# Deeper expert pipeline: larger slot ring, three-deep up/gelu buffers, and the second routing plan spread over slots

A Trainium2 kernel in raw Bass, reviewed for correctness before it was run.

## The reference

~~~python
import numpy as np
import jax
import jax.numpy as jnp
def _softmax(x, axis=-1):
    return jax.nn.softmax(x, axis=axis)
def _gelu(x):
    return jax.nn.gelu(x, approximate=True)
def _silu(x):
    return jax.nn.silu(x)
def _sigmoid(x):
    return jax.nn.sigmoid(x)
def _layernorm(x, axis=-1, eps=1e-05):
    m = jnp.mean(x, axis=axis, keepdims=True)
    v = jnp.var(x, axis=axis, keepdims=True)
    return (x - m) / jnp.sqrt(v + eps)
def _scatter_add(tgt, idx, src, axis=0):
    return tgt.at[idx].add(src)
def _segment_sum(src, seg, n):
    return jax.ops.segment_sum(src, seg, n)
kernel_name = 'mk_flamingo_gated_d1_seqx_r8_e5e71d'
def setup_inputs(seed: int=0):
    np.random.seed(seed)
    _w = jnp.asarray
    def _rec_inputs():
        import jax
        import jax.numpy as jnp
        _rk = jax.random.key(seed)
        x = 2.818e-05 + 1 * jax.random.normal(jax.random.fold_in(_rk, 1), (32, 128, 128), jnp.float32)
        _lenS = 128 - jax.random.randint(jax.random.fold_in(_rk, 7), (32,), 0, max(1, 128 // 4) + 1, jnp.int32)
        _lenS2 = 128 - jax.random.randint(jax.random.fold_in(_rk, 8), (32,), 0, max(1, 128 // 4) + 1, jnp.int32)
        _ctx_2048P = jax.random.normal(jax.random.fold_in(_rk, 11), (32, 16, 256), jnp.float32)
        _ctx_2048c = jax.random.dirichlet(jax.random.fold_in(_rk, 511), 0.3 * jnp.ones((16,), jnp.float32), (32, 128))
        _ctx_2048t = jnp.einsum('bsk,bkd->bsd', _ctx_2048c, _ctx_2048P)
        _ctx_2048t = _ctx_2048t * jax.lax.rsqrt(jnp.mean(jnp.square(_ctx_2048t)) + 1e-12) * 0.953939
        ctx_2048 = -0.000125008 + 0.999885 * (_ctx_2048t + 0.3 * jax.random.normal(jax.random.fold_in(_rk, 611), (32, 128, 256), jnp.float32))
        _validS = jnp.arange(128)[None, :] < _lenS[:, None]
        _validS2 = jnp.arange(128)[None, :] < _lenS2[:, None]
        _causal = jnp.tril(jnp.ones((128, 128), dtype=bool))
        mask_BxS2_fk1 = jnp.where(jnp.broadcast_to(_validS2[:, :], (32, 128)), 1.0, 0.0).astype(jnp.float32)
        _g = jax.random.normal(jax.random.fold_in(_rk, 9001), (2, 1), jnp.float32)
        _g = jnp.sign(_g) * jnp.maximum(jnp.abs(_g), 1.0) + (_g == 0) * 1.0
        g_xattn = _g[0]
        g_ffn = _g[1]
        return (x, ctx_2048, mask_BxS2_fk1, g_xattn, g_ffn)
    x, ctx_2048, mask_BxS2_fk1, g_xattn, g_ffn = _rec_inputs()
    def _L0_xattn_setup():
        import jax, jax.numpy as jnp
        import numpy as np
        B, S, T = (32, 64, 64)
        SRC_SIZE, TGT_SIZE, OUT_SIZE, NUM_HEAD = (256, 128, 128, 8)
        HEAD_DIM = OUT_SIZE // NUM_HEAD
        key = jax.random.key(seed)
        ks = jax.random.split(key, 12)
        src = jax.random.normal(ks[0], (B, S, SRC_SIZE), dtype=jnp.float32)
        tgt = jax.random.normal(ks[1], (B, T, TGT_SIZE), dtype=jnp.float32)
        src_mask = (jax.random.uniform(ks[2], (B, S)) > 0.3).astype(jnp.float32)
        src_mask = src_mask.at[:, 0].set(1.0)
        tgt_mask = (jax.random.uniform(ks[3], (B, T)) > 0.3).astype(jnp.float32)
        tgt_mask = tgt_mask.at[:, 0].set(1.0)
        def lin(k, out_f, in_f):
            return jax.random.normal(k, (out_f, in_f), dtype=jnp.float32) / np.sqrt(in_f)
        W_src = lin(ks[4], 2 * OUT_SIZE, SRC_SIZE)
        b_src = jnp.zeros((2 * OUT_SIZE,), jnp.float32)
        W_tgt = lin(ks[5], OUT_SIZE, TGT_SIZE)
        b_tgt = jnp.zeros((OUT_SIZE,), jnp.float32)
        W_out = lin(ks[6], OUT_SIZE, OUT_SIZE + TGT_SIZE)
        b_out = jnp.zeros((OUT_SIZE,), jnp.float32)
        return {'src': src, 'tgt': tgt, 'src_mask': src_mask, 'tgt_mask': tgt_mask, 'W_src': W_src, 'b_src': b_src, 'W_tgt': W_tgt, 'b_tgt': b_tgt, 'W_out': W_out, 'b_out': b_out}
    _L0_xattn_all = _L0_xattn_setup()
    _L0_xattn_in = {k: v for k, v in _L0_xattn_all.items() if k in ('W_src', 'b_src', 'W_tgt', 'b_tgt', 'W_out', 'b_out')}
    del _L0_xattn_all
    def _L0_ffn_setup():
        import jax, jax.numpy as jnp
        import numpy as np
        B, S, D, H, E = (2, 256, 128, 512, 8)
        key = jax.random.key(seed)
        k0, k1, k2, k3 = jax.random.split(key, 4)
        x = jax.random.normal(k0, (B, S, D), dtype=jnp.float32)
        router_w = jax.random.normal(k1, (E, D), dtype=jnp.float32) * 0.02
        w1 = jax.random.normal(k2, (E, D, H), dtype=jnp.float32) * 0.02
        w2 = jax.random.normal(k3, (E, H, D), dtype=jnp.float32) * 0.02
        return {'x': x, 'router_w': router_w, 'w1': w1, 'w2': w2}
    _L0_ffn_all = _L0_ffn_setup()
    _L0_ffn_in = {k: v for k, v in _L0_ffn_all.items() if k in ('router_w', 'w1', 'w2')}
    del _L0_ffn_all
    return {'x': x, 'ctx_2048': ctx_2048, 'mask_BxS2_fk1': mask_BxS2_fk1, 'g_xattn': g_xattn, 'g_ffn': g_ffn, 'L0_xattn_W_src': _L0_xattn_in['W_src'], 'L0_xattn_b_src': _L0_xattn_in['b_src'], 'L0_xattn_W_tgt': _L0_xattn_in['W_tgt'], 'L0_xattn_b_tgt': _L0_xattn_in['b_tgt'], 'L0_xattn_W_out': _L0_xattn_in['W_out'], 'L0_xattn_b_out': _L0_xattn_in['b_out'], 'L0_ffn_router_w': _L0_ffn_in['router_w'], 'L0_ffn_w1': _L0_ffn_in['w1'], 'L0_ffn_w2': _L0_ffn_in['w2']}
def reference(x, ctx_2048, mask_BxS2_fk1, g_xattn, g_ffn, L0_xattn_W_src, L0_xattn_b_src, L0_xattn_W_tgt, L0_xattn_b_tgt, L0_xattn_W_out, L0_xattn_b_out, L0_ffn_router_w, L0_ffn_w1, L0_ffn_w2):
    import jax
    import jax.numpy as jnp
    def _L0_xattn_ref(src, tgt, src_mask, tgt_mask, W_src, b_src, W_tgt, b_tgt, W_out, b_out):
        import jax, jax.numpy as jnp
        import numpy as np
        B, S, T = (32, 64, 64)
        SRC_SIZE, TGT_SIZE, OUT_SIZE, NUM_HEAD = (256, 128, 128, 8)
        HEAD_DIM = OUT_SIZE // NUM_HEAD
        b, s, _ = src.shape
        t = tgt.shape[1]
        src_trans = jnp.einsum('bsf,of->bso', src, W_src) + b_src
        tgt_trans = jnp.einsum('btf,of->bto', tgt, W_tgt) + b_tgt
        src_trans = src_trans * src_mask[:, :, None]
        tgt_trans = tgt_trans * tgt_mask[:, :, None]
        src_key, src_val = jnp.split(src_trans, 2, axis=2)
        k = src_key.reshape(b, s, NUM_HEAD, HEAD_DIM)
        v = src_val.reshape(b, s, NUM_HEAD, HEAD_DIM)
        q = tgt_trans.reshape(b, t, NUM_HEAD, HEAD_DIM)
        scores = jnp.einsum('bthd,bshd->bhts', q, k) / np.sqrt(HEAD_DIM)
        scores = jnp.where(src_mask[:, None, None, :] == 0, -jnp.inf, scores)
        attn = jax.nn.softmax(scores, axis=-1)
        tgt_update = jnp.einsum('bhts,bshd->bthd', attn, v).reshape(b, t, OUT_SIZE)
        cat_tgt = jnp.concatenate([tgt, tgt_update], axis=2)
        return jnp.einsum('btf,of->bto', cat_tgt, W_out) + b_out
    def _L0_ffn_ref(x, router_w, w1, w2):
        import jax, jax.numpy as jnp
        import numpy as np
        B, S, D, H, E = (2, 256, 128, 512, 8)
        b, s, d = x.shape
        e = router_w.shape[0]
        xf = x.reshape(-1, d)
        probs = jax.nn.softmax(xf @ router_w.T, axis=-1)
        topv, topi = jax.lax.top_k(probs, 2)
        topv = topv / (topv.sum(axis=-1, keepdims=True) + 1e-09)
        cw = (jax.nn.one_hot(topi, e, dtype=xf.dtype) * topv[..., None]).sum(axis=1)
        h = jax.nn.gelu(jnp.einsum('td,edh->teh', xf, w1), approximate=False)
        y = jnp.einsum('teh,ehd->ted', h, w2)
        out = jnp.einsum('te,ted->td', cw, y)
        return out.reshape(b, s, d)
    x = x + jnp.tanh(g_xattn[0]) * _L0_xattn_ref(ctx_2048, _layernorm(x, axis=-1), mask_BxS2_fk1, mask_BxS2_fk1, L0_xattn_W_src, L0_xattn_b_src, L0_xattn_W_tgt, L0_xattn_b_tgt, L0_xattn_W_out, L0_xattn_b_out)
    x = x + jnp.tanh(g_ffn[0]) * _L0_ffn_ref(_layernorm(x, axis=-1), L0_ffn_router_w, L0_ffn_w1, L0_ffn_w2)
    return x
_drawn_inputs = setup_inputs
def setup_inputs(seed=0):
    import zlib
    import numpy as np
    out = dict(_drawn_inputs(seed))
    spreads = {'L0_xattn_b_src': (0.0, 0.1), 'L0_xattn_b_tgt': (0.0, 0.769), 'L0_xattn_b_out': (0.0, 0.1)}
    factors = {}
    for name, (base, spread) in spreads.items():
        noise = np.random.default_rng([zlib.crc32(name.encode()), seed]).standard_normal(out[name].shape)
        drawn = base * np.exp(spread * noise) if base else spread * noise
        out[name] = jnp.asarray(drawn.astype(out[name].dtype))
    for name, factor in factors.items():
        out[name] = (out[name] * factor).astype(out[name].dtype)
    return out
~~~

## The kernel before

This version passed the check below.

Parts that the change does not touch are left out, as marked.

~~~python
from contextlib import ExitStack
import concourse.bass as bass
from concourse import mybir
F32 = mybir.dt.float32
BF16 = mybir.dt.bfloat16
U32 = mybir.dt.uint32
I32 = mybir.dt.int32
F32R = mybir.dt.float32r
ALU = mybir.AluOpType
ACT = mybir.ActivationFunctionType
AX = mybir.AxisListType
BATCH = 32
T = 128
D = 128
SRC = 256
FCH = SRC // 128
HEADS = 8
HD = D // HEADS
HALF = HEADS // 2
VPAD = 32
EXPERTS = 8
HID = 512
HCH = HID // 128
GROUP = 4
GROUPS = BATCH // GROUP
EPS = 1e-5
SCALE = float(HD) ** -0.5
MASKED = 1e30
LAG_PROJ = 4
LAG_SCORE = 5
LAG_ST = 6
LAG_PV = 7
LAG_O = 8
LAG_OUT = 3
LAG_ROUTE = 4
LAG_SEND = 5
DRAINED = GROUPS + LAG_SEND
GROUPS_A = 5
PARTS = (range(0, GROUPS_A), range(GROUPS_A, GROUPS))
TAIL = GROUPS_A + LAG_SEND
ROW = D + 2
CAP = BATCH * T
REGION = CAP + 256
PICKS = 2 * BATCH * T
RING = 8
XRING = 4
LAG_UP = 1
LAG_DOWN = 2
SPARE = EXPERTS - 1
SLOTS_OF = tuple(len(p) * GROUP * T * 2 // 128 + SPARE for p in PARTS)
FIRST_OF = (0, SLOTS_OF[0])
START_OF = (0, GROUPS_A * GROUP * T + 128)
SLOTS = sum(SLOTS_OF)
SLOTS_A = SLOTS_OF[0]
NOWHERE = 1 << 20
SENDS = (range(0), range(0, 3), range(3, 6), range(6, 8))
KQ = 4
PER = 3
ADD_FROM = SLOTS_A + 11
def each_step(body):
    for g in range(TAIL):
        for k in range(GROUP):
            body(g, k)
def each_slot(step, slot):
    j = 0
    for g in range(TAIL, DRAINED):
        for k in range(GROUP):
            step(g, k)
# ... lines 69 to 91 left out
def gated_cross_attention_moe(nc, x, ctxT, mask, weights, vectors, w1, w2, ident_c, tables_c,
                              integers_c, rows, picked, out):
    with ExitStack() as stack:
        def sb(name, shape, dt=F32):
            return stack.enter_context(nc.sbuf_tensor(name, shape, dt))
        def bank(name, cols=512):
            return stack.enter_context(nc.psum_tensor(name, [128, cols], F32))
        def sem(name):
            return stack.enter_context(nc.semaphore(name))
# ... lines 101 to 197 left out
        sexp = sb("sexp", [128, SLOTS])
        sgone = sb("sgone", [128, SLOTS])
        srow = sb("srow", [128, SLOTS])
        slot_row = sb("slot_row", [128, SLOTS], I32)
        slot_exp = sb("slot_exp", [128, SLOTS], I32)
        prow = sb("prow", [128, EXPERTS])
        pad_row = sb("pad_row", [128, 2, EXPERTS], I32)
        xg = sb("xg", [128, RING, ROW])
        xt = sb("xt", [128, XRING, 128])
        w1c = sb("w1c", [128, 2, HID])
        yo = sb("yo", [128, RING, D])
        hid = probT[:, :, 0:HCH, :]
        def pairs(ap):
            return ap.rearrange("p (g b k d) -> p g b k d", b=GROUP, k=2, d=D)
        quads = pairs(maskbc[:, :])
        keys = pairs(kblk[:, :, :, :].bitcast(F32).rearrange("p r h t -> p (r h t)"))
        queries = pairs(qblk[:, :, :, :].rearrange("p r h t -> p (r h t)"))
        yb = [quads[:, 0], quads[:, 1], quads[:, 2], quads[:, 3], keys[:, 0],
              keys[:, 1], queries[:, 0], queries[:, 1]]
        ps_ts = bank("ps_ts", 2 * 512)
        ps_st = bank("ps_st", 2 * 512)
        ps_score = [ps_ts[:, 0:512], ps_ts[:, 512:1024]]
        ps_xT = bank("ps_xT")
        ps_proj = bank("ps_proj")
        ps_o = bank("ps_o")
        ps_tail = bank("ps_tail")
        ps_y = [ps_proj, ps_o]
        ps_x = [ps_xT, ps_st[:, 0:512]]
        s_ident = sem("s_ident")
        s_wts = sem("s_wts")
        s_tables = sem("s_tables")
# ... lines 229 to 308 left out
        ROUTE = 23
        SELECTED = 18
        STATS = 2 * GROUP
        POS = 5
        SEND = 16 * 2 * GROUP
        PLAN = 16
        PAD_ROWS = 3
# ... lines 316 to 320 left out
        ROWS = (slice(0, 64), slice(64, 128))
        def flat(ap):
            return ap.rearrange("p a b -> p (a b)")
        def heads(ap):
            return ap.rearrange("p (h s) -> p h s", h=HALF)
        def seqs(ap):
            return ap.rearrange("p (b s) -> p b s", b=GROUP)
        def experts_of(engine, first, count):
            at = (slot_exp[0:1, first:first + count] if isinstance(first, int)
                  else slot_exp[0:1, bass.ds(first, count)])
# ... lines 331 to 336 left out
        def _(sp):
            def row_of(at, highest):
                return nc.values_load(
                    at, engines=[mybir.EngineType.SP], min_val=0, max_val=highest,
# ... lines 341 to 344 left out
            sp.dma_start(wts[:, :], weights).then_inc(s_wts, 16)
            sp.dma_start(vecs[:, :], vectors.broadcast_to([128, D + 2])).then_inc(s_wts, 16)
            for b in range(2):
                sp.dma_start(ctxs[:, b, :, :], ctxT[:, b, :, :]).then_inc(s_ctx[b], 16)
            sp.dma_start(maskbc[:, 0:M0], mask_v[:, 0:M0].broadcast_to([128, M0])).then_inc(s_mask0, 16)
            sp.dma_start(tables[:, :], tables_c).then_inc(s_tables, 16)
            sp.dma_start(maskn[:, :], mask).then_inc(s_tables, 16)
# ... lines 352 to 355 left out
            sp.dma_start(integers[:, :], integers_c).then_inc(s_ints, 16)
            def loads(g, more=True, experts=False):
                if more:
                    sp.wait_ge(s_x, 16 * (g + 1))
                    sp.dma_start(xs[:, bass.ds(GROUP * (g + 1), GROUP), :],
                                 x_v[:, bass.ds(GROUP * (g + 1), GROUP), :]).then_inc(s_x, 16)
                    wait(sp, s_mask, 16 * (g - 1))
                    sp.dma_start(maskbc[:, bass.ds(GROUP * T * (g + 1), GROUP * T)],
                                 mask_v[:, bass.ds(GROUP * T * (g + 1), GROUP * T)]
                                 .broadcast_to([128, GROUP * T])).then_inc(s_mask, 16)
                for b in range(GROUP):
                    sp.wait_ge(s_proj, GROUP * g + (b - GROUP + 1))
# ... lines 368 to 379 left out
            loads(GROUPS - 1, more=False)
            for e in range(EXPERTS):
                sp.dma_start(w2s[:, e, :, :], w2[e, :, :].rearrange("(c p) d -> p c d", p=128)
                             ).then_inc(s_ffnw, 16)
            sp.wait_ge(s_pad0, 2)
            for start in START_OF:
                zeros = EXPERTS * REGION + start
                sp.dma_start(rows[zeros:zeros + 128 * SPARE, :].rearrange("(i p) c -> p i c", p=128),
                             padrow[:, :].unsqueeze(1).broadcast_to([128, SPARE, ROW])).then_inc(s_pads, 16)
            def pads(part):
                sp.wait_ge(s_plan, PLAN * part + PAD_ROWS)
                for e in range(EXPERTS):
                    r = row_of(pad_row[0:1, part, e:e + 1], EXPERTS * REGION - 128)
                    sp.dma_start(rows[bass.ds(r, 128), :], padrow[:, :]).then_inc(s_pads, 16)
            def scattered(part):
                sp.wait_ge(s_plan, PLAN * part + PLAN)
                sp.wait_ge(s_pads, 16 * (2 + EXPERTS * (part + 1)))
                for G in PARTS[part][-2:]:
                    i, used = outbox(G)
                    sp.wait_ge(s_send[i], SEND * (used + 1))
            def load(j):
                r = j % RING
                at = row_of(slot_row[0:1, j:j + 1], (EXPERTS + 1) * REGION - 128)
                if j >= RING:
                    sp.wait_ge(f_send[r], 16 * (j // RING))
                sp.dma_start(xg[:, r, :], rows[bass.ds(at, 128), :]).then_inc(f_load[r], 16)
            def gather(G):
                sp.dma_start(yb[G], picked_v[:, GROUP * G:GROUP * (G + 1), :, :]).then_inc(s_yb[G], 16)
            pads(0)
            scattered(0)
            for j in range(SLOTS_A - RING):
                load(j)
            pads(1)
            for j in range(SLOTS_A - RING, SLOTS_A):
                load(j)
            scattered(1)
            for j in range(SLOTS_A, SLOTS_A + RING):
                load(j)
            for G in PARTS[0]:
                gather(G)
                load(SLOTS_A + RING + G)
            for j in range(SLOTS_A + RING + GROUPS_A, SLOTS):
                load(j)
            for r in range(RING):
                sp.wait_ge(f_send[r], 16 * len(range(r, SLOTS, RING)))
            for G in PARTS[1]:
                gather(G)
            sp.wait_ge(s_out, 16 * GROUPS)
        @block.gpsimd
        def _(pool):
# ... lines 430 to 433 left out
            def step(g, k):
                G = group(g, 0)
                if k == 1 and G is not None:
# ... lines 437 to 441 left out
                    pool.wait_ge(s_nm1, G + 1)
                    nc.gpsimd.tensor_tensor(mr1[:, :], nm1[:, :], rs1[:, :], ALU.mult).then_inc(s_mr1, 1)
                G = group(g, LAG_OUT)
                if k == 2 and G is not None:
# ... lines 446 to 450 left out
                if n is not None:
# ... lines 452 to 456 left out
                    nc.gpsimd.tensor_tensor(
                        kblk[:, r, :, :], kT[:, r, :].unsqueeze(1).broadcast_to([128, HALF, T]),
                        headcol[:, :].unsqueeze(2).broadcast_to([128, HALF, T]), ALU.mult).then_inc(s_kblk, 1)
                    pool.wait_ge(s_q, n + 1)
                    wait(pool, s_st, n - 3)
                    nc.gpsimd.tensor_tensor(
                        qblk[:, r, :, :], qT[:, r, :].unsqueeze(1).broadcast_to([128, HALF, T]),
                        headcol[:, :].unsqueeze(2).broadcast_to([128, HALF, T]), ALU.mult).then_inc(s_qblk, 1)
                G = group(g, 1)
                if k == 0 and G is not None:
# ... lines 467 to 470 left out
                    nc.gpsimd.tensor_scalar(pen[:, cols], maskbc[:, cols], -1.0, MASKED,
                                            ALU.add, ALU.mult).then_inc(s_pen, 1)
                G = group(g, LAG_SEND)
                if SENDS[k] and G is not None:
# ... lines 475 to 485 left out
                G = group(g, 0)
# ... lines 487 to 517 left out
        def _(act):
# ... lines 519 to 525 left out
            def step(g, k):
# ... lines 527 to 543 left out
                G = group(g, LAG_OUT)
                if k == 0 and G is not None:
                    act.wait_ge(s_onTp, G + 1)
                    wait(act, s_oproj, G)
                    nc.scalar.activation(flat(onT[:, :, :]), ps_tail[:, :], ACT.Copy).then_inc(s_onT, 1)
                n = sequence(g, k, LAG_PROJ)
                if n is not None:
                    act.wait_ge(s_proj, n + 1)
                    wait(act, s_st, n - 3)
                    nc.scalar.activation(kT[:, (k - LAG_PROJ) % KQ, :], ps_proj[:, 0:T], ACT.Identity,
                                         bias=bkey).then_inc(s_k, 1)
                    wait(act, s_pv, n - 3)
                    nc.scalar.activation(
                        vals[:, (k - LAG_PROJ) % 4, :, 0:HD],
                        ps_proj[:, 2 * T:3 * T].rearrange("p (h c) -> p h c", c=HD),
                        ACT.Copy).then_inc(s_v, 1)
                G = group(g, LAG_ROUTE)
                if k == 0 and G is not None:
                    act.wait_ge(s_x2Tp, G + 1)
                    wait(act, s_lg, G)
                    nc.scalar.activation(flat(x2nT[:, :, :]), ps_tail[:, :],
                                         ACT.Copy).then_inc(s_x2nT, 1)
                n = sequence(g, k, LAG_PV)
                if n is not None:
                    act.wait_ge(s_pv, n + 1)
                    wait(act, s_o, n)
                    nc.scalar.activation(flat(oT[:, :, :]), ps_o[:, 0:2 * T], ACT.Copy).then_inc(s_oT, 1)
                n = sequence(g, k, LAG_PROJ)
                if n is not None:
                    act.wait_ge(s_q, n + 1)
                    wait(act, s_sc, n - 3)
                    nc.scalar.activation(qTr[:, (k - LAG_PROJ) % KQ, :], qT[:, (k - LAG_PROJ) % KQ, :],
                                         ACT.Copy).then_inc(s_qr, 1)
                G = group(g, LAG_ROUTE)
                if k == 2 and G is not None:
                    act.wait_ge(s_rt, ROUTE * G + 2)
                    nc.scalar.activation(flat(lexp[:, :, :]), flat(lcen[:, :, :]),
                                         ACT.Exp).then_inc(s_lexp, 1)
                G = group(g, LAG_ROUTE)
                if k == 1 and G is not None:
                    box, used = outbox(G)
                    wait(act, s_send[box], SEND * used)
                    for i in range(2):
                        nc.scalar.activation(xr[:, box, i, :, 0:D], x2n[:, :, :],
                                             ACT.Copy).then_inc(s_xr, 1)
                G = group(g, 0)
                if k == 2 and G is not None:
                    act.wait_ge(s_mr1, G + 1)
                    wait(act, s_xT, GROUP * (G - 1) + 3)
                    normalise(G, range(3))
                if k == 3 and G is not None:
                    wait(act, s_xT, GROUP * G)
                    normalise(G, range(3, GROUP))
            each_step(step)
            nc.scalar.activation(ascratch[:, :], tgates[:, :], ACT.Gelu)
            act.wait_ge(s_pv, BATCH)
            def store(G):
                act.wait_ge(s_y2, G + 1)
                act.dma_start(out_v[:, GROUP * G:GROUP * (G + 1), :],
                              xs[:, GROUP * G:GROUP * (G + 1), :]).then_inc(s_out, 16)
            def slot(n):
                j = slot_of(n, 0)
                if j is not None:
                    act.wait_ge(f_xT, j + 1)
                    wait(act, f_up, j - XRING + 1)
                    nc.scalar.activation(xt[:, j % XRING, :], ps_x[j % 2][:, 0:128],
                                         ACT.Copy).then_inc(f_xt, 1)
                j = slot_of(n, LAG_UP)
                if j is not None:
                    act.wait_ge(f_up, j + 1)
                    wait(act, f_down, j - 1)
                    nc.scalar.activation(hid[:, j % 2, :, :], heads(ps_score[j % 2][:, :]),
                                         ACT.Gelu).then_inc(f_gelu, 1)
                G, late = divmod(n - ADD_FROM - 3, 2)
                if G in PARTS[0] and not late:
                    store(G)
            each_slot(step, slot)
            for G in PARTS[1]:
                store(G)
        @block.vector
        def _(dve):
# ... lines 625 to 629 left out
            def statistics(G, s, st, mv, ve, nm, done, used):
# ... lines 631 to 639 left out
                dve.wait_ge(s, STATS * G + STATS)
                nc.vector.tensor_scalar(nm[:, :], mv[:, :, 0], -1.0, None, ALU.mult).then_inc(done[0], 1)
                nc.vector.tensor_scalar(ve[:, :], mv[:, :, 1], EPS, None, ALU.add).then_inc(done[1], 1)
            def early_setup():
                dve.wait_ge(s_gate, 1)
                nc.vector.tensor_scalar(flat(wout_g[:, :, :]), wout, tgates[:, 0:1], None,
                                        ALU.mult).then_inc(s_setup, 1)
                nc.vector.tensor_scalar(bout_g[:, :], bout, tgates[:, 0:1], None,
                                        ALU.mult).then_inc(s_setup, 1)
                dve.wait_ge(s_tables, 32)
                dve.wait_ge(s_ident, 16)
                nc.vector.memset(ones_b[:, :], 1.0).then_inc(s_ones, 1)
                nc.vector.tensor_reduce(headcol[:, :], headmask.rearrange("p (i a) -> p a i", a=HALF), AX.X,
                                        ALU.add).then_inc(s_late, 1)
                nc.vector.tensor_scalar(negident[:, :], ident[:, :], -1.0, None, ALU.mult).then_inc(s_late, 1)
                dve.wait_ge(s_maskT, 1)
                nc.vector.tensor_scalar(pencol[:, :], ps_tail[:, D:D + BATCH], -1.0, MASKED,
                                        ALU.add, ALU.mult).then_inc(s_pencol, 1)
                dve.wait_ge(s_bias, 1)
                dve.wait_ge(s_setup, 2)
                nc.vector.tensor_tensor(bout_g[:, :], bout_g[:, :], ps_tail[:, 0:D],
                                        ALU.add).then_inc(s_setup, 1)
            def late_setup():
                nc.vector.memset(padrow[:, 0:D], 0.0).then_inc(s_pad0, 1)
                nc.vector.memset(before[:, :], 0.0).then_inc(s_late, 1)
                nc.vector.memset(rsum[:, :, :], 1.0).then_inc(s_late, 1)
                dve.wait_ge(s_tables, 32)
                dve.wait_ge(s_ints, 16)
                nc.vector.tensor_copy(padrow[:, D:ROW].bitcast(I32), padmeta).then_inc(s_pad0, 1)
                nc.vector.tensor_copy(strict_b[:, :], strict).then_inc(s_late, 1)
                nc.vector.tensor_scalar(regions[:, 0, :], iota8, float(REGION), None, ALU.mult).then_inc(s_late, 1)
                nc.vector.tensor_scalar(regions[:, 1, :], iota8, float(REGION), float(START_OF[1]), ALU.mult,
                                        ALU.add).then_inc(s_late, 1)
                dve.wait_ge(s_late, 7)
                settled()
            def routing(G):
                at = [0]
                def then(ins):
                    at[0] += 1
                    ins.then_inc(s_rt, 1)
                def done(count):
                    dve.wait_ge(s_rt, ROUTE * G + count)
                def per_expert(ap):
                    return ap.unsqueeze(2).broadcast_to([128, GROUP, EXPERTS])
# ... lines 684 to 732 left out
            def label(G):
                box, used = outbox(G)
                wait(dve, s_send[box], SEND * used)
                nc.vector.tensor_copy(
                    xr[:, box, :, :, D + 1].bitcast(I32),
                    dest[:, bass.ds(GROUP * G, GROUP), :].rearrange("p b k -> p k b")).then_inc(s_rt, 1)
                dve.wait_ge(s_rt, ROUTE * G + 21)
                nc.vector.tensor_tensor(
                    xr[:, box, :, :, D].rearrange("p k b -> p b k"), topp[:, :, :],
                    tw[:, :].unsqueeze(2).broadcast_to([128, GROUP, 2]), ALU.mult).then_inc(s_rt, 1)
                dve.wait_ge(s_rt, ROUTE * G + ROUTE)
            def place_picks(G):
# ... lines 745 to 750 left out
            def position(G):
                dve.wait_ge(s_pos, POS * G + 1)
                nc.vector.tensor_tensor(
                    placed[:, :, :, :], sel[:, :, :, :],
                    place[:, :, :].unsqueeze(1).broadcast_to([128, 2, GROUP, EXPERTS]),
                    ALU.mult).then_inc(s_pos, 1)
                nc.vector.tensor_tensor(before[:, :], before[:, :], picks[:, :], ALU.add).then_inc(s_pos, 1)
                dve.wait_ge(s_pos, POS * G + 2)
                nc.vector.tensor_reduce(pos[:, :, :], placed[:, :, :, :], AX.X, ALU.add).then_inc(s_pos, 1)
                box, used = outbox(G)
                wait(dve, s_send[box], SEND * used)
                dve.wait_ge(s_pos, POS * G + 4)
                nc.vector.tensor_copy(posi[:, box, :, :], pos[:, :, :]).then_inc(s_pos, 1)
            def plan(part):
                at = [0]
                count, first = SLOTS_OF[part], FIRST_OF[part]
                mine = slice(first, first + count)
                total_at = (ps_xT, ps_tail)[part]
                def then(ins):
                    at[0] += 1
                    ins.then_inc(s_plan, 1)
                    dve.wait_ge(s_plan, PLAN * part + at[0])
                dve.wait_ge(s_total, part + 1)
                then(nc.vector.tensor_copy(total[:, :], total_at[:, 0:EXPERTS]))
                then(nc.vector.tensor_tensor(prow[:, :], total[:, :], regions[:, part, :], ALU.add))
                then(nc.vector.tensor_copy(pad_row[:, part, :], prow[:, :]))
                then(nc.vector.tensor_scalar(srow[:, 0:BATCH], iota[:, 0:BATCH], 128.0, None, ALU.mult))
                then(nc.vector.tensor_tensor(
                    more[:, :, :], total[:, :].unsqueeze(2).broadcast_to([128, EXPERTS, BATCH]),
                    srow[:, 0:BATCH].unsqueeze(1).broadcast_to([128, EXPERTS, BATCH]), ALU.is_gt))
                then(nc.vector.tensor_reduce(nslots[:, :], more[:, :, :], AX.X, ALU.add))
                then(nc.vector.tensor_tensor(
                    upto[:, :, :], below,
                    nslots[:, :].unsqueeze(1).broadcast_to([128, EXPERTS, EXPERTS]), ALU.mult))
                then(nc.vector.tensor_reduce(ends[:, :], upto[:, :, :], AX.X, ALU.add))
                then(nc.vector.tensor_tensor(
                    past[:, 0:count, :], iota[:, 0:count].unsqueeze(2).broadcast_to([128, count, EXPERTS]),
                    ends[:, :].unsqueeze(1).broadcast_to([128, count, EXPERTS]), ALU.is_ge))
                then(nc.vector.tensor_tensor(
                    gone[:, 0:count, :], past[:, 0:count, :],
                    nslots[:, :].unsqueeze(1).broadcast_to([128, count, EXPERTS]), ALU.mult))
                then(nc.vector.tensor_reduce(sexp[:, 0:count], past[:, 0:count, :], AX.X, ALU.add))
                then(nc.vector.tensor_reduce(sgone[:, 0:count], gone[:, 0:count, :], AX.X, ALU.add))
                then(nc.vector.tensor_tensor(srow[:, 0:count], iota[:, 0:count], sgone[:, 0:count], ALU.subtract))
                then(nc.vector.tensor_scalar(sgone[:, 0:count], srow[:, 0:count], 128.0, float(START_OF[part]),
                                             ALU.mult, ALU.add))
                then(nc.vector.scalar_tensor_tensor(slot_row[:, mine], sexp[:, 0:count], float(REGION),
                                                    sgone[:, 0:count], ALU.mult, ALU.add))
                then(nc.vector.tensor_scalar(slot_exp[:, mine], sexp[:, 0:count], float(EXPERTS - 1), None,
                                             ALU.min))
                assert at[0] == PLAN
            parts = []
            def step(g, k):
                G = group(g, LAG_SEND)
                if k == 0 and G is not None:
                    place_picks(G)
                n = sequence(g, k, LAG_SCORE)
                if n is not None:
                    dve.wait_ge(s_sc, n + 1)
                    wait(dve, s_st, n - 3)
                    nc.vector.tensor_reduce(
                        rowmax[:, (k - LAG_SCORE) % KQ, :],
# ... lines 813 to 815 left out
                if n is not None:
# ... lines 817 to 823 left out
                    nc.vector.tensor_tensor(
                        on[:, (k - LAG_O) % GROUP, :].rearrange("p (h c) -> p h c", c=HD),
                        o3[:, :, 0:HD], rsum[:, r, :].unsqueeze(2).broadcast_to([128, HEADS, HD]),
                        ALU.mult).then_inc(s_on, 1)
                if k == 3 and group(g, LAG_ROUTE) is not None:
                    parts[1]()
# ... lines 830 to 832 left out
                if n is not None:
# ... lines 834 to 840 left out
                    nc.vector.scalar_tensor_tensor(
                        qT[:, (k - LAG_PROJ) % KQ, :], ps_proj[:, T:2 * T], bqry, maskbc[:, cols],
                        ALU.add, ALU.mult).then_inc(s_q, 1)
                    dve.wait_ge(s_xb, g)
                    x1 = xs[:, bass.ds(n, 1), :].rearrange("p o d -> p (o d)")
                    nc.vector.tensor_tensor(x1, ps_proj[:, 3 * T:4 * T], x1, ALU.add).then_inc(s_xo, 1)
                G = group(g, LAG_SEND)
                if k == 0 and G is not None:
                    label(G)
                    position(G)
                if (g, k) == (TAIL - 1, 1):
                    plan(0)
                    nc.vector.memset(before[:, :], 0.0).then_inc(s_reset, 1)
                if (g, k) == (DRAINED - 1, 3):
                    plan(1)
                G = group(g, LAG_OUT)
                if k == 3 and G is not None:
                    dve.wait_ge(s_rs2, G + 1)
                    dve.wait_ge(s_nm2, G + 1)
                    wait(dve, s_x2Tp, G)
                    wait(dve, s_xr, 2 * G)
                    for b in range(GROUP):
                        nc.vector.tensor_scalar(
                            x2n[:, b, :],
                            xs[:, bass.ds(GROUP * G + b, 1), :].rearrange("p o d -> p (o d)"),
                            nm2[:, b:b + 1], rs2[:, b:b + 1], ALU.add, ALU.mult).then_inc(s_x2n, 1)
                G = group(g, 0)
                if k == 0 and G is not None:
                    dve.wait_ge(s_x, 16 * (G + 1))
                    statistics(G, s_st1, st1, mv1, ve1, nm1, (s_nm1, s_ln1), s_xn)
                G = group(g, LAG_OUT)
                if k == 1 and G is not None:
                    dve.wait_ge(s_oproj, G + 1)
                    wait(dve, s_xo, GROUP * G + GROUP)
                    x4 = xs[:, bass.ds(GROUP * G, GROUP), :]
                    nc.vector.tensor_tensor(x4, seqs(ps_tail[:, :]), x4, ALU.add).then_inc(s_x2, 1)
                    dve.wait_ge(s_x2, G + 1)
                    statistics(G, s_st2, st2, mv2, ve2, nm2, (s_nm2, s_ln2), s_x2n)
                G = group(g, LAG_ROUTE)
                if k == 2 and G is not None:
                    parts[:] = routing(G)
                    parts[0]()
                if isinstance(g, int) and (g, k) == (0, 1):
                    early_setup()
                if isinstance(g, int) and (g, k) == (1, 0):
                    late_setup()
            each_step(step)
            dve.wait_ge(s_w1, 16 * GROUP)
            turn = {}
            def slot(n):
                j = slot_of(n, 0)
                if j is not None:
                    if j % RING == 0:
                        turn["experts"] = experts_of(mybir.EngineType.DVE, j, min(RING, SLOTS - j))
                    wait(dve, f_up, j - 1)
                    nc.vector.tensor_copy(
                        w1c[:, j % 2, :],
                        w1s[:, turn["experts"][j % RING], :].rearrange("p o h -> p (o h)")).then_inc(f_w1, 1)
                j = slot_of(n, LAG_DOWN)
                if j is not None:
                    r = j % RING
                    dve.wait_ge(f_down, j + 1)
                    wait(dve, f_send[r], 16 * (j // RING))
                    nc.vector.tensor_scalar(yo[:, r, :], ps_y[j % 2][:, 0:D], xg[:, r, D:D + 1], None,
                                            ALU.mult).then_inc(f_y, 1)
                G, second = divmod(n - ADD_FROM, 2)
                if G in PARTS[0]:
# ... lines 908 to 921 left out
        def _(pe):
# ... lines 923 to 929 left out
            def step(g, k):
# ... lines 931 to 937 left out
                if n is not None:
# ... lines 939 to 945 left out
                    for h in range(HEADS):
                        last = nc.tensor.matmul(ps_st[:, h * T:(h + 1) * T],
                                                rowmax[:, r, h:h + 1].broadcast_to([128, 128]),
                                                negident[:, :], start=False, stop=h % HALF == HALF - 1)
                    last.then_inc(s_st, 1)
                n = sequence(g, k, LAG_SCORE)
                if n is not None:
# ... lines 953 to 969 left out
                G = group(g, LAG_OUT)
# ... lines 971 to 998 left out
                G = group(g, LAG_ROUTE)
                if k == 0 and G is not None:
# ... lines 1001 to 1003 left out
                    for b in range(GROUP):
                        last = nc.tensor.transpose(ps_tail[:, b * T:(b + 1) * T], x2n[:, b, :], ident[:, :])
                    last.then_inc(s_x2Tp, 1)
                G = group(g, LAG_OUT)
                if k == 1 and G is not None:
                    pe.wait_ge(s_onT, G + 1)
                    wait(pe, s_x2nT, G)
                    for b in range(GROUP):
                        last = nc.tensor.matmul(ps_tail[:, b * D:(b + 1) * D], onT[:, b, :],
                                                wout_g[:, 1, :], start=True, stop=True)
                    last.then_inc(s_oproj, 1)
                G = group(g, LAG_ROUTE)
                if k == 2 and G is not None:
                    pe.wait_ge(s_x2nT, G + 1)
                    wait(pe, s_x2, min(G + 2, GROUPS) if isinstance(G, int) else G + 2)
                    wait(pe, s_pos, POS * (G - 1) + 1)
                    for b in range(GROUP):
                        last = nc.tensor.matmul(ps_tail[:, b * 128:(b + 1) * 128], x2nT[:, b, :],
                                                router, start=True, stop=True)
                    last.then_inc(s_lg, 1)
                n = sequence(g, k, LAG_PV)
                if n is not None:
# ... lines 1026 to 1031 left out
                    for h in range(HEADS):
                        q = h % HALF
                        last = nc.tensor.matmul(
                            ps_o[VPAD * q:VPAD * (q + 1), (h // HALF) * T:(h // HALF + 1) * T],
                            vals[:, (k - LAG_PV) % 4, h, :], probT[:, r, h, :], start=True, stop=True)
                    last.then_inc(s_pv, 1)
                G = group(g, LAG_ROUTE)
                if k == 3 and G is not None:
                    pe.wait_ge(s_rt, ROUTE * G + SELECTED)
                    if G == GROUPS_A:
                        pe.wait_ge(s_reset, 1)
                    if isinstance(G, int) and G == 0:
                        pe.wait_ge(s_late, 7)
# ... lines 1045 to 1055 left out
                if (g, k) == (TAIL - 1, 1):
                    pe.wait_ge(s_pos, POS * GROUPS_A)
                    pe.wait_ge(s_xnT, BATCH)
                    nc.tensor.matmul(ps_xT[:, 0:EXPERTS], ones_b[:, :], before[:, :], start=True,
                                     stop=True).then_inc(s_total, 1)
                if (g, k) == (DRAINED - 1, 2):
                    pe.wait_ge(s_pos, POS * GROUPS)
                    nc.tensor.matmul(ps_tail[:, 0:EXPERTS], ones_b[:, :], before[:, :], start=True,
                                     stop=True).then_inc(s_total, 1)
            each_step(step)
            pe.wait_ge(s_ffnw, 16 * EXPERTS)
            pe.wait_ge(s_plan, PLAN)
            pe.wait_ge(s_exp, BATCH)
            pe.wait_ge(s_max, BATCH)
            pe.wait_ge(s_xo, BATCH)
            pe.wait_ge(s_on, BATCH)
            turn = {}
            def slot(n):
                if n % RING == 0:
                    first = max(n - LAG_DOWN, 0)
                    if first + RING + LAG_UP > SLOTS_A:
                        pe.wait_ge(s_plan, 2 * PLAN)
                    turn["first"] = first
                    turn["experts"] = experts_of(mybir.EngineType.PE, first,
                                                 min(n + RING - LAG_DOWN, SLOTS) - first)
                j = slot_of(n, 0)
                if j is not None:
                    r = j % RING
                    pe.wait_ge(f_load[r], 16 * (j // RING + 1))
                    wait(pe, f_xt, j - 1)
                    nc.tensor.transpose(ps_x[j % 2][:, 0:128], xg[:, r, 0:D], ident[:, :]).then_inc(f_xT, 1)
                j = slot_of(n, LAG_UP)
                if j is not None:
                    pe.wait_ge(f_xt, j + 1)
                    pe.wait_ge(f_w1, j + 1)
                    wait(pe, f_gelu, j - 1)
                    for c in range(HCH):
                        last = nc.tensor.matmul(
                            ps_score[j % 2][:, c * 128:(c + 1) * 128],
                            w1c[:, j % 2, c * 128:(c + 1) * 128],
                            xt[:, j % XRING, :], start=True, stop=True)
                    last.then_inc(f_up, 1)
                j = slot_of(n, LAG_DOWN)
                if j is not None:
                    e = turn["experts"][j - turn["first"]]
                    pe.wait_ge(f_gelu, j + 1)
                    wait(pe, f_y, j - 1)
                    for c in range(HCH):
                        last = nc.tensor.matmul(ps_y[j % 2][:, 0:D], hid[:, j % 2, c, :],
                                                w2s[:, e, c, :].rearrange("p o d -> p (o d)"),
                                                start=(c == 0), stop=(c == HCH - 1))
                    last.then_inc(f_down, 1)
            each_slot(step, slot)
def kernel(x, ctx_2048, mask_BxS2_fk1, g_xattn, g_ffn, L0_xattn_W_src, L0_xattn_b_src,
           L0_xattn_W_tgt, L0_xattn_b_tgt, L0_xattn_W_out, L0_xattn_b_out, L0_ffn_router_w,
           L0_ffn_w1, L0_ffn_w2):
    import numpy as np
    import concourse.bacc as bacc
# ... lines 1114 to 1121 left out
    arrays = {
# ... lines 1123 to 1131 left out
        "tables_c": np.concatenate([
            np.kron(np.eye(HEADS), np.ones((HD, 1))), np.tile(np.arange(SLOTS + EXPERTS), (128, 1)),
            np.triu(np.ones((128, 128)), 1),
            np.tile(np.tril(np.ones((EXPERTS, EXPERTS))).reshape(1, -1), (128, 1))],
            axis=1).astype(np.float32),
        "integers_c": np.concatenate([dest, np.tile(np.array([0, NOWHERE], np.int32), (128, 1))], axis=1),
# ... lines 1138 to 1140 left out
    args = {k: nc.dram_tensor(k, a.shape, mybir.dt.from_np(a.dtype), kind="ExternalInput").ap()
            for k, a in arrays.items()}
    out = nc.dram_tensor("out", [BATCH, T, D], F32, kind="ExternalOutput").ap()
    rows = nc.dram_tensor("rows", [(EXPERTS + 1) * REGION, ROW], F32, kind="Internal").ap()
    picked = nc.dram_tensor("picked", [PICKS, D], F32, kind="Internal").ap()
# ... lines 1146 to 1149 left out
~~~

## The change

The expert phase now keeps more work in flight. `RING` grows to 12, the up and down stages lag by 2 and 4 slots, and `w1c`, `hid` and `ps_score` become three deep, with the third score bank taken from the idle half of `ps_st`. The second plan is split into four parts that run on the Vector engine at the head of four consecutive slots, so it no longer stalls the pipeline in one block. On the sync queue the second part's pad rows are interleaved with the last loads of the first part. Register batches of expert numbers stay at eight through the new `REGS`.

~~~diff
--- before.py
+++ after.py
@@ -41,12 +41,14 @@
 ROW = D + 2
 CAP = BATCH * T
 REGION = CAP + 256
 PICKS = 2 * BATCH * T
-RING = 8
+RING = 12
+REGS = 8
 XRING = 4
-LAG_UP = 1
-LAG_DOWN = 2
+LAG_UP = 2
+LAG_DOWN = 4
+DEEP = 3
 SPARE = EXPERTS - 1
 SLOTS_OF = tuple(len(p) * GROUP * T * 2 // 128 + SPARE for p in PARTS)
 FIRST_OF = (0, SLOTS_OF[0])
 START_OF = (0, GROUPS_A * GROUP * T + 128)
@@ -55,8 +57,9 @@
 NOWHERE = 1 << 20
 SENDS = (range(0), range(0, 3), range(3, 6), range(6, 8))
 KQ = 4
 PER = 3
+PLAN_AT = PER * (GROUP * (DRAINED - TAIL) - 1)
 ADD_FROM = SLOTS_A + 11
 def each_step(body):
     for g in range(TAIL):
         for k in range(GROUP):
@@ -203,11 +206,11 @@
         prow = sb("prow", [128, EXPERTS])
         pad_row = sb("pad_row", [128, 2, EXPERTS], I32)
         xg = sb("xg", [128, RING, ROW])
         xt = sb("xt", [128, XRING, 128])
-        w1c = sb("w1c", [128, 2, HID])
+        w1c = sb("w1c", [128, DEEP, HID])
         yo = sb("yo", [128, RING, D])
-        hid = probT[:, :, 0:HCH, :]
+        hid = probT[:, :, :, :].rearrange("p r (a c) t -> p (r a) c t", c=HCH)
         def pairs(ap):
             return ap.rearrange("p (g b k d) -> p g b k d", b=GROUP, k=2, d=D)
         quads = pairs(maskbc[:, :])
         keys = pairs(kblk[:, :, :, :].bitcast(F32).rearrange("p r h t -> p (r h t)"))
@@ -215,9 +218,9 @@
         yb = [quads[:, 0], quads[:, 1], quads[:, 2], quads[:, 3], keys[:, 0],
               keys[:, 1], queries[:, 0], queries[:, 1]]
         ps_ts = bank("ps_ts", 2 * 512)
         ps_st = bank("ps_st", 2 * 512)
-        ps_score = [ps_ts[:, 0:512], ps_ts[:, 512:1024]]
+        ps_score = [ps_ts[:, 0:512], ps_ts[:, 512:1024], ps_st[:, 512:1024]]
         ps_xT = bank("ps_xT")
         ps_proj = bank("ps_proj")
         ps_o = bank("ps_o")
         ps_tail = bank("ps_tail")
@@ -385,13 +388,11 @@
             for start in START_OF:
                 zeros = EXPERTS * REGION + start
                 sp.dma_start(rows[zeros:zeros + 128 * SPARE, :].rearrange("(i p) c -> p i c", p=128),
                              padrow[:, :].unsqueeze(1).broadcast_to([128, SPARE, ROW])).then_inc(s_pads, 16)
-            def pads(part):
-                sp.wait_ge(s_plan, PLAN * part + PAD_ROWS)
-                for e in range(EXPERTS):
-                    r = row_of(pad_row[0:1, part, e:e + 1], EXPERTS * REGION - 128)
-                    sp.dma_start(rows[bass.ds(r, 128), :], padrow[:, :]).then_inc(s_pads, 16)
+            def pad(part, e):
+                r = row_of(pad_row[0:1, part, e:e + 1], EXPERTS * REGION - 128)
+                sp.dma_start(rows[bass.ds(r, 128), :], padrow[:, :]).then_inc(s_pads, 16)
             def scattered(part):
                 sp.wait_ge(s_plan, PLAN * part + PLAN)
                 sp.wait_ge(s_pads, 16 * (2 + EXPERTS * (part + 1)))
                 for G in PARTS[part][-2:]:
@@ -404,15 +405,18 @@
                     sp.wait_ge(f_send[r], 16 * (j // RING))
                 sp.dma_start(xg[:, r, :], rows[bass.ds(at, 128), :]).then_inc(f_load[r], 16)
             def gather(G):
                 sp.dma_start(yb[G], picked_v[:, GROUP * G:GROUP * (G + 1), :, :]).then_inc(s_yb[G], 16)
-            pads(0)
+            sp.wait_ge(s_plan, PAD_ROWS)
+            for e in range(EXPERTS):
+                pad(0, e)
             scattered(0)
-            for j in range(SLOTS_A - RING):
+            for j in range(SLOTS_A - EXPERTS):
                 load(j)
-            pads(1)
-            for j in range(SLOTS_A - RING, SLOTS_A):
-                load(j)
+            sp.wait_ge(s_plan, PLAN + PAD_ROWS)
+            for e in range(EXPERTS):
+                load(SLOTS_A - EXPERTS + e)
+                pad(1, e)
             scattered(1)
             for j in range(SLOTS_A, SLOTS_A + RING):
                 load(j)
             for G in PARTS[0]:
@@ -610,10 +614,10 @@
                                          ACT.Copy).then_inc(f_xt, 1)
                 j = slot_of(n, LAG_UP)
                 if j is not None:
                     act.wait_ge(f_up, j + 1)
-                    wait(act, f_down, j - 1)
-                    nc.scalar.activation(hid[:, j % 2, :, :], heads(ps_score[j % 2][:, :]),
+                    wait(act, f_down, j - DEEP + 1)
+                    nc.scalar.activation(hid[:, j % DEEP, :, :], heads(ps_score[j % DEEP][:, :]),
                                          ACT.Gelu).then_inc(f_gelu, 1)
                 G, late = divmod(n - ADD_FROM - 3, 2)
                 if G in PARTS[0] and not late:
                     store(G)
@@ -769,38 +773,44 @@
                 def then(ins):
                     at[0] += 1
                     ins.then_inc(s_plan, 1)
                     dve.wait_ge(s_plan, PLAN * part + at[0])
-                dve.wait_ge(s_total, part + 1)
-                then(nc.vector.tensor_copy(total[:, :], total_at[:, 0:EXPERTS]))
-                then(nc.vector.tensor_tensor(prow[:, :], total[:, :], regions[:, part, :], ALU.add))
-                then(nc.vector.tensor_copy(pad_row[:, part, :], prow[:, :]))
-                then(nc.vector.tensor_scalar(srow[:, 0:BATCH], iota[:, 0:BATCH], 128.0, None, ALU.mult))
-                then(nc.vector.tensor_tensor(
-                    more[:, :, :], total[:, :].unsqueeze(2).broadcast_to([128, EXPERTS, BATCH]),
-                    srow[:, 0:BATCH].unsqueeze(1).broadcast_to([128, EXPERTS, BATCH]), ALU.is_gt))
-                then(nc.vector.tensor_reduce(nslots[:, :], more[:, :, :], AX.X, ALU.add))
-                then(nc.vector.tensor_tensor(
-                    upto[:, :, :], below,
-                    nslots[:, :].unsqueeze(1).broadcast_to([128, EXPERTS, EXPERTS]), ALU.mult))
-                then(nc.vector.tensor_reduce(ends[:, :], upto[:, :, :], AX.X, ALU.add))
-                then(nc.vector.tensor_tensor(
-                    past[:, 0:count, :], iota[:, 0:count].unsqueeze(2).broadcast_to([128, count, EXPERTS]),
-                    ends[:, :].unsqueeze(1).broadcast_to([128, count, EXPERTS]), ALU.is_ge))
-                then(nc.vector.tensor_tensor(
-                    gone[:, 0:count, :], past[:, 0:count, :],
-                    nslots[:, :].unsqueeze(1).broadcast_to([128, count, EXPERTS]), ALU.mult))
-                then(nc.vector.tensor_reduce(sexp[:, 0:count], past[:, 0:count, :], AX.X, ALU.add))
-                then(nc.vector.tensor_reduce(sgone[:, 0:count], gone[:, 0:count, :], AX.X, ALU.add))
-                then(nc.vector.tensor_tensor(srow[:, 0:count], iota[:, 0:count], sgone[:, 0:count], ALU.subtract))
-                then(nc.vector.tensor_scalar(sgone[:, 0:count], srow[:, 0:count], 128.0, float(START_OF[part]),
-                                             ALU.mult, ALU.add))
-                then(nc.vector.scalar_tensor_tensor(slot_row[:, mine], sexp[:, 0:count], float(REGION),
-                                                    sgone[:, 0:count], ALU.mult, ALU.add))
-                then(nc.vector.tensor_scalar(slot_exp[:, mine], sexp[:, 0:count], float(EXPERTS - 1), None,
-                                             ALU.min))
-                assert at[0] == PLAN
+                def counted():
+                    dve.wait_ge(s_total, part + 1)
+                    then(nc.vector.tensor_copy(total[:, :], total_at[:, 0:EXPERTS]))
+                    then(nc.vector.tensor_tensor(prow[:, :], total[:, :], regions[:, part, :], ALU.add))
+                    then(nc.vector.tensor_copy(pad_row[:, part, :], prow[:, :]))
+                    then(nc.vector.tensor_scalar(srow[:, 0:BATCH], iota[:, 0:BATCH], 128.0, None, ALU.mult))
+                def spread():
+                    then(nc.vector.tensor_tensor(
+                        more[:, :, :], total[:, :].unsqueeze(2).broadcast_to([128, EXPERTS, BATCH]),
+                        srow[:, 0:BATCH].unsqueeze(1).broadcast_to([128, EXPERTS, BATCH]), ALU.is_gt))
+                    then(nc.vector.tensor_reduce(nslots[:, :], more[:, :, :], AX.X, ALU.add))
+                    then(nc.vector.tensor_tensor(
+                        upto[:, :, :], below,
+                        nslots[:, :].unsqueeze(1).broadcast_to([128, EXPERTS, EXPERTS]), ALU.mult))
+                    then(nc.vector.tensor_reduce(ends[:, :], upto[:, :, :], AX.X, ALU.add))
+                def passed():
+                    then(nc.vector.tensor_tensor(
+                        past[:, 0:count, :], iota[:, 0:count].unsqueeze(2).broadcast_to([128, count, EXPERTS]),
+                        ends[:, :].unsqueeze(1).broadcast_to([128, count, EXPERTS]), ALU.is_ge))
+                    then(nc.vector.tensor_tensor(
+                        gone[:, 0:count, :], past[:, 0:count, :],
+                        nslots[:, :].unsqueeze(1).broadcast_to([128, count, EXPERTS]), ALU.mult))
+                    then(nc.vector.tensor_reduce(sexp[:, 0:count], past[:, 0:count, :], AX.X, ALU.add))
+                    then(nc.vector.tensor_reduce(sgone[:, 0:count], gone[:, 0:count, :], AX.X, ALU.add))
+                def placed_slots():
+                    then(nc.vector.tensor_tensor(srow[:, 0:count], iota[:, 0:count], sgone[:, 0:count], ALU.subtract))
+                    then(nc.vector.tensor_scalar(sgone[:, 0:count], srow[:, 0:count], 128.0, float(START_OF[part]),
+                                                 ALU.mult, ALU.add))
+                    then(nc.vector.scalar_tensor_tensor(slot_row[:, mine], sexp[:, 0:count], float(REGION),
+                                                        sgone[:, 0:count], ALU.mult, ALU.add))
+                    then(nc.vector.tensor_scalar(slot_exp[:, mine], sexp[:, 0:count], float(EXPERTS - 1), None,
+                                                 ALU.min))
+                    assert at[0] == PLAN
+                return counted, spread, passed, placed_slots
             parts = []
+            second_plan = []
             def step(g, k):
                 G = group(g, LAG_SEND)
                 if k == 0 and G is not None:
                     place_picks(G)
@@ -847,13 +857,8 @@
                 G = group(g, LAG_SEND)
                 if k == 0 and G is not None:
                     label(G)
                     position(G)
-                if (g, k) == (TAIL - 1, 1):
-                    plan(0)
-                    nc.vector.memset(before[:, :], 0.0).then_inc(s_reset, 1)
-                if (g, k) == (DRAINED - 1, 3):
-                    plan(1)
                 G = group(g, LAG_OUT)
                 if k == 3 and G is not None:
                     dve.wait_ge(s_rs2, G + 1)
                     dve.wait_ge(s_nm2, G + 1)
@@ -879,24 +884,35 @@
                 G = group(g, LAG_ROUTE)
                 if k == 2 and G is not None:
                     parts[:] = routing(G)
                     parts[0]()
+                if (g, k) == (TAIL - 1, 1):
+                    counted, spread, passed, placed_slots = plan(0)
+                    counted()
+                    spread()
+                    passed()
+                    placed_slots()
+                    nc.vector.memset(before[:, :], 0.0).then_inc(s_reset, 1)
+                if (g, k) == (DRAINED - 1, 3):
+                    second_plan[:] = plan(1)
                 if isinstance(g, int) and (g, k) == (0, 1):
                     early_setup()
                 if isinstance(g, int) and (g, k) == (1, 0):
                     late_setup()
             each_step(step)
             dve.wait_ge(s_w1, 16 * GROUP)
             turn = {}
             def slot(n):
+                if 0 <= n - PLAN_AT < 4:
+                    second_plan[n - PLAN_AT]()
                 j = slot_of(n, 0)
                 if j is not None:
-                    if j % RING == 0:
-                        turn["experts"] = experts_of(mybir.EngineType.DVE, j, min(RING, SLOTS - j))
-                    wait(dve, f_up, j - 1)
+                    if j % REGS == 0:
+                        turn["experts"] = experts_of(mybir.EngineType.DVE, j, min(REGS, SLOTS - j))
+                    wait(dve, f_up, j - DEEP + 1)
                     nc.vector.tensor_copy(
-                        w1c[:, j % 2, :],
-                        w1s[:, turn["experts"][j % RING], :].rearrange("p o h -> p (o h)")).then_inc(f_w1, 1)
+                        w1c[:, j % DEEP, :],
+                        w1s[:, turn["experts"][j % REGS], :].rearrange("p o h -> p (o h)")).then_inc(f_w1, 1)
                 j = slot_of(n, LAG_DOWN)
                 if j is not None:
                     r = j % RING
                     dve.wait_ge(f_down, j + 1)
@@ -1070,15 +1086,15 @@
             pe.wait_ge(s_xo, BATCH)
             pe.wait_ge(s_on, BATCH)
             turn = {}
             def slot(n):
-                if n % RING == 0:
+                if n % REGS == 0:
                     first = max(n - LAG_DOWN, 0)
-                    if first + RING + LAG_UP > SLOTS_A:
+                    if first + REGS > SLOTS_A:
                         pe.wait_ge(s_plan, 2 * PLAN)
                     turn["first"] = first
                     turn["experts"] = experts_of(mybir.EngineType.PE, first,
-                                                 min(n + RING - LAG_DOWN, SLOTS) - first)
+                                                 min(n + REGS - LAG_DOWN, SLOTS) - first)
                 j = slot_of(n, 0)
                 if j is not None:
                     r = j % RING
                     pe.wait_ge(f_load[r], 16 * (j // RING + 1))
@@ -1087,22 +1103,22 @@
                 j = slot_of(n, LAG_UP)
                 if j is not None:
                     pe.wait_ge(f_xt, j + 1)
                     pe.wait_ge(f_w1, j + 1)
-                    wait(pe, f_gelu, j - 1)
+                    wait(pe, f_gelu, j - DEEP + 1)
                     for c in range(HCH):
                         last = nc.tensor.matmul(
-                            ps_score[j % 2][:, c * 128:(c + 1) * 128],
-                            w1c[:, j % 2, c * 128:(c + 1) * 128],
+                            ps_score[j % DEEP][:, c * 128:(c + 1) * 128],
+                            w1c[:, j % DEEP, c * 128:(c + 1) * 128],
                             xt[:, j % XRING, :], start=True, stop=True)
                     last.then_inc(f_up, 1)
                 j = slot_of(n, LAG_DOWN)
                 if j is not None:
                     e = turn["experts"][j - turn["first"]]
                     pe.wait_ge(f_gelu, j + 1)
                     wait(pe, f_y, j - 1)
                     for c in range(HCH):
-                        last = nc.tensor.matmul(ps_y[j % 2][:, 0:D], hid[:, j % 2, c, :],
+                        last = nc.tensor.matmul(ps_y[j % 2][:, 0:D], hid[:, j % DEEP, c, :],
                                                 w2s[:, e, c, :].rearrange("p o d -> p (o d)"),
                                                 start=(c == 0), stop=(c == HCH - 1))
                     last.then_inc(f_down, 1)
             each_slot(step, slot)
~~~

## The check

The check is the build for the chip, then a run in the instruction-level simulator with its race detector on. The run must end, and the outputs must be finite and agree with the reference within bounds. The ways it can end:

A. it passes
B. a data race: two accesses to the same memory (SBUF, PSUM or DRAM) that nothing orders, a PSUM bank conflict among them
C. a semaphore race: a wait that different increments can meet, or an increment or clear that is not ordered with a wait and can change what the wait sees
D. deadlock or hang: instructions wait on each other for ever, whether the build finds the cycle, the simulator stops, or the run times out
E. NaN or inf turns up in an output or on the way
F. wrong values: finite, but they differ from the reference by more than the check allows
G. a read of memory that was never written or still holds another tile's data, or an access out of bounds
H. the build refuses the kernel: no space, an operand or instruction that the hardware rules do not allow, or a check of the builder such as low-precision accumulation
I. the chip stops the program with an error

## The review, before the run

Constants: `SLOTS_OF` = (47, 31), `SLOTS` = 78, `TAIL` = 10, `DRAINED` = 13, `PLAN_AT` = 3·11 = 33.

**Three-deep buffers.**
- `w1c[:, j % DEEP]`: the Vector engine waits `f_up >= j-2`, so up(j-3) has finished reading.
- `ps_score[j % DEEP]`: PE waits `f_gelu >= j-2`, so gelu(j-3) has read the bank.
- `hid[:, j % DEEP]`: ACT waits `f_down >= j-2`, so down(j-3) is done.
- `xt` (4 deep, `f_up >= j-3`), `ps_x` (`f_xt >= j-1`) and `ps_y` (`f_y >= j-1`) are unchanged and still match their depths.

**New memory behind them.**
- `ps_st[:, 512:1024]` is a different bank from `ps_x[1]` = `ps_st[:, 0:512]`. Attention's use of it ends before `pe.wait_ge(s_exp, BATCH)`. The visible tail steps use `ps_tail`.
- The new `hid` view reaches `probT[:, 0, 4:8]`. `act.wait_ge(s_pv, BATCH)` covers all PV reads of `probT`. Merging `(r a)` is stride-compatible, and at least four entries exist.

**Cycles.** In slot n, PE does transpose n, up n-2 and down n-4. Up needs the ACT copy and the `w1c` copy from slot n-2. Down needs the gelu from slot n-2 and the `yo` from slot n-2. ACT's gelu n-2 needs down n-5, from PE slot n-1. `yo` n-4 needs PE slot n. Every wait points to the same slot in a consistent order, or to an earlier one.

**Ring of 12.** Load j waits for send j-12 on `f_send[r]`. Only one send per semaphore is in flight, so no increment can stand in for another. Loads 0–38, 39–46, 47–58, 59–63 and 64–77 cover every slot once. `gather(0)` follows load 58, which waits `f_send[10] >= 64`, so slot 46 is sent. Loads 47–58 together prove slots 35–46, so all of part 0 is in `picked`. The Vector add at n = 58 needs only `yo` 46, from n = 50.

**Second plan.** The step at (12,3) creates closures only, and slots 33–36 run them. That assumes each step is followed by `PER` slots; the rest of `each_slot` is not shown, but the constant follows this form. `ps_tail[:, 0:8]`, written at (12,2), has no visible later writer. Each `then` waits for its own increment, so splitting the plan loses no ordering. The Vector engine first reads a part-1 expert in its batch at j = 40 (columns 40–47), after slot 36. PE's batch at n = 40 covers 36–43 and needs no wait. Its batch at n = 48 starts at 44, and 44+8 > 47 takes the `2 * PLAN` wait. The batch at n = 0 has 4 entries and the one at n = 80 has 2; the indices `j - first` fit.

**Sync queue.** `s_plan >= 19` is met at Vector slot 33, which needs PE slots up to 32 and so only loads already issued (up to 38). Load 46 needs send 34, hence Vector n = 38, past the plan, which waits for nothing from SP. Pads total 2+8+8 = 18 DMAs, matching 288. Part-1 pads start at row 2688 of each region or later, beyond part-0 loads, which end by 2688.

**plan(0)** now follows the `s_oproj` work of step (9,1). PE's total matmul needs `s_pos` from (9,0), so no new cycle appears. `before` is cleared only after `s_total`, and PE waits `s_reset` before group 5.

**Numerics and reads.** The arithmetic is unchanged. `xg` is loaded before use, and `yo` and `w1c` are written before use.

**Least trusted.** The hidden allocations deserve the least trust. `xg`, `yo` and `w1c` add about 6.2 KB per partition. A rough sum gives around 190 KB of the about 208 KiB that the Trainium skill's SBUF page calls usable. Eight more semaphores also look affordable. A hidden alias on the second half of `probT` is possible, but the visible aliases are all declared together and none touches it.

A 87%, B 4%, C 1%, D 3%, E 0.5%, F 1%, G 0.5%, H 3%, I 0%.

Forecast: A

## The result

The version passed the check. It also gave the right result on a Trainium2 chip.

## Why

The change moves several distances at once: buffer depths, stage lags, ring length and the place of the second plan. It holds because each wait threshold still fits the distance that it guards. No run with a part left out is shown, so every slip named below is "not run".

**Three-deep buffers.** Before up(j) writes `ps_score[j % DEEP]`, PE has `wait(pe, f_gelu, j - DEEP + 1)`. That is j-2 gelus, so gelu(j-3), the last reader of that bank, is done. `wait(act, f_down, j - DEEP + 1)` does the same for `hid`, and `wait(dve, f_up, j - DEEP + 1)` for `w1c`. A threshold one lower would no longer cover the reader three slots back by itself; for `ps_score` the order would then rest on `pe.wait_ge(f_gelu, j + 1)` of down(j-3), one PE slot earlier.

**The third bank.** `ps_st[:, 512:1024]` is the other 2 KiB bank from `ps_x[1]`, which is `ps_st[:, 0:512]`. `pe.wait_ge(s_exp, BATCH)` stands before the first slot in PE's code. Choosing the lower half would have put transposes and up matmuls on the same columns. The wider `hid` view enters the upper heads of `probT`, and `act.wait_ge(s_pv, BATCH)` stands before ACT's first gelu into `hid`.

**The second plan's place.** In code order, SP issues loads 0 to 38, then `sp.wait_ge(s_plan, PLAN + PAD_ROWS)`, that is 19, then load 39. The third instruction of `counted()` supplies 19, at the head of Vector slot 33. To get there the Vector engine finishes slot 32, which needs down(28) in PE slot 32 and so load 32, already issued.

The margin can be counted. If `counted()` stood at the head of slot 40, it would follow slot 39's `yo` 35. That waits for down(35) in PE slot 39, which follows the transpose of slot 39 and so load 39, and load 39 stands behind SP's wait. That would be a cycle (not run). Against this cycle slot 33 leaves six slots of room; the Vector engine's read of the results at j = 40, below, leaves only four.

The plan must also finish before its results are read. `placed_slots` runs in slot 36. The Vector engine's batch at j = 40 reads columns 40 to 47, the first to include a part-1 column. PE's batch at n = 40 reads 36 to 43. Its batch at n = 48 reads 44 to 51, and `first + REGS > SLOTS_A` (52 > 47) takes the `2 * PLAN` wait. Splitting the plan drops no order, because `then` waits after every instruction. The loop in `each_slot` is partly left out, but had slot 33 come before step (12,3), `second_plan[0]` on an empty list would have failed at build time.

**The ring.** Load j waits `16 * (j // RING)` on `f_send[j % 12]`. Loads 0–38, 39–46, 47–58, 59–63 and 64–77 take each of the 78 slots once. `gather(0)` follows load 58, and loads 47 to 58 together wait for the sends of slots 35 to 46. So all of part 0 is in `picked` before the first gather.

**Pads.** Part-1 pads, before issued in one block between loads 38 and 39, now alternate with loads 39 to 46. Part 0 gives one expert at most 2560 rows, and its pad block ends by 2688. Part 1 starts at `START_OF[1]` = 2688, so the two sets of rows are disjoint. The total is 2 + 8 + 8 = 18 DMAs, the 288 that `scattered(1)` waits for. `scattered(0)` wants 160 while only ten pad DMAs have been issued, so no later one can fill its count.

**plan(0).** It now follows the `s_oproj` wait of step (9,1). PE issues the output projection before its `s_total` matmul in that step, so the two engines keep the same order.

The evidence does not settle how much SBUF is left, nor the exact margins inside the send code on the Pool engine, which is left out.

## On a chip

A simulator pass cannot by itself show that engine timing on silicon never brings two engines onto one PSUM bank; the Trainium skill's PSUM page says such a collision raises an error status and can corrupt data. Here the chip run is shown to give the right result. No timing is shown, so nothing says whether the deeper pipeline is faster.

## The review in hindsight

The review was right. The step that decided it was the count for the sync queue: "`s_plan >= 19` is met at Vector slot 33, which needs PE slots up to 32 and so only loads already issued (up to 38)". It turns the sync queue's dependency on the second plan into two numbers. The second step that mattered was matching the batches of expert numbers against slot 36, for the Vector engine and for PE separately.

Two points could be tighter. It left "That assumes each step is followed by `PER` slots" open, although an empty `second_plan` would fail at build. The "around 190 KB" in its least-trusted paragraph is not derived from the lines printed, so that figure carried no weight.

## What to carry to other kernels

When a ring or a pipeline lag changes, recompute each wait as "count needed before this trip's write" and check that it names the reader exactly one depth back. When work moves from one block into later loop trips, find the latest trip at which its consumers on other queues can still be fed, and the first trip that reads its result. When one constant served two purposes, as `RING` did for buffers and register batches, check every use after it is split. A bank borrowed for a new role needs both a wait for its old readers and a check against the other borrowers of the same tensor.
